# A change to a kernel

A Trainium2 kernel in raw Bass. Each change is traced through the code before it is run; then its result is given, and at the end why.

## The inputs

From the reference program:

~~~python
kernel_name = 'mk_adj_preln_d4_adj_r2_a3d23a'
~~~

The reference program's inputs, by name, type and shape:

~~~text
x: float32 [1354, 256]
adj: float32 [1354, 1354]
L0_gnn_W_sa: float32 [256, 256]
L0_gnn_a_sa: float32 [1, 512]
L0_gnn_W_gcnb: float32 [256, 256]
L0_gnn_b_gcnb: float32 [256]
L0_gnn_Wa: float32 [1, 512]
L0_gnn_ba: float32 [1]
L0_gnn_Wb: float32 [1, 512]
L0_gnn_bb: float32 [1]
L1_gnn_W: float32 [4, 64, 64]
L1_gnn_V: float32 [4, 2, 64, 1]
L1_gnn_enc_bn_gamma: float32 [256]
L1_gnn_enc_bn_beta: float32 [256]
L1_gnn_enc_mlp_W: float32 [256, 256]
L1_gnn_enc_mlp_b: float32 [256]
L1_gnn_enc_mlp_bn_gamma: float32 [256]
L1_gnn_enc_mlp_bn_beta: float32 [256]
L1_gnn_dec_mlp_W: float32 [256, 256]
L1_gnn_dec_mlp_b: float32 [256]
L1_gnn_dec_mlp_bn_gamma: float32 [256]
L1_gnn_dec_mlp_bn_beta: float32 [256]
L2_gnn_W: float32 [256, 256]
L2_gnn_b: float32 [256]
L3_gnn_weight: float32 [256, 256]
L3_gnn_bias: float32 [256]
~~~

## The kernel

This version passes the check below. Parts that the changes do not touch are left out, as marked.

~~~python
from contextlib import ExitStack
import concourse.bass as bass
from concourse import mybir
F32 = mybir.dt.float32
F16 = mybir.dt.float16
ALU = mybir.AluOpType
ACT = mybir.ActivationFunctionType
AX_X = mybir.AxisListType.X
ds = bass.ds
P = 128
LN_EPS = 1e-5
BN_EPS = 1e-6
# ... lines 13 to 15 left out
def gnn_stack(nc, x_in, adj_t, weights, blocks, cols, rows, out):
    N = out.shape[0]
    D = out.shape[1]
    T = -(-N // P)
    NP = T * P
    W = adj_t.shape[1]
    NC = 3
    C = W // NC
    LAST = N - (T - 1) * P
    F = D // P
    H = 4
# ... lines 27 to 29 left out
    (W_SA, W_SA_T, MLP_E, MLP_D, W_L2, W_L3) = range(6)
    (W_BD, W_BD_T) = range(2)
    (E_G, E_B, EM_B, EM_G, EM_BB, DM_B, DM_G, DM_BB) = range(8)
    R_GCNB, R_L2B, R_L3B, R_BA = 0, D, 2 * D, 3 * D
    NR = 3 * D + 2
    with ExitStack() as ctx:
        def sb(name, width, dt=F32):
            return ctx.enter_context(nc.sbuf_tensor("sb_" + name, [P, width], dt))
        def sem(name):
            return ctx.enter_context(nc.semaphore(name))
        at = sb("adj_t", T * W, F16)
# ... lines 41 to 45 left out
        s_acc = shared[:, T * D:T * D + NP]
        d_acc = shared[:, T * D + NP:T * D + NP + NP // 2].bitcast(F16)
        back = shared[:, 0:RING * W]
        ht = sb("ht", F * NP)
        ga = sb("ga", F * NP)
        gb = sb("gb", F * NP)
        rinv = sb("rinv", F * NP)
        frow = sb("frow", H * W)
# ... lines 54 to 61 left out
        rowv = sb("rowv", NR)
# ... lines 63 to 67 left out
        c1 = sb("c1", F * 8)
        f2 = sb("f2", H * T)
        ident = sb("ident", P)
        ones = sb("ones", P)
        ones16 = sb("ones16", 2, F16)
# ... lines 73 to 82 left out
        nodev = sb("nodev", 16 * T)
        bnst = sb("bnst", F * NC * 6)
        bnag = sb("bnag", F * 2)
        bnv = sb("bnv", F * 4)
# ... lines 87 to 97 stand in the diff
        spill = nc.dram_tensor("spill", [2 * T * P, W], F32, kind="Internal").ap()
        def fm(a, width=NP):
            return a[:, :].rearrange("p (f n) -> p f n", f=F)
        def chunks(a, f=0, width=NP):
            return a[:, f * width:f * width + W].rearrange("p (c n) -> p c n", c=NC)
        adj_ld = [sem(f"adj_loaded{j}") for j in range(T)]
# ... lines 104 to 109 stand in the diff
        consts = sem("consts_ready")
        stats_done = sem("stats_done")
        x_done = sem("x_done")
        lnvar = sem("ln_var")
        lnpow = sem("ln_pow")
        h_done = sem("h_done")
        h16_hi = sem("h_high_part")
        h16_done = sem("h16_done")
        tr_done = sem("transposed")
        tr_copied = sem("transposes_copied")
        dve_own = sem("dve_own")
        act_own = sem("act_own")
        pool_own = sem("pool_own")
        c0_mm, c0_copied, r3_mm, r3_copied, srow_mm, srow_copied = (
            sem("c0_mm"), sem("c0_copied"), sem("r3_mm"), sem("r3_copied"), sem("srow_mm"), sem("srow_copied"))
        cb_ready = sem("cb_ready")
        agg_done, agg_copied = sem("aggregated"), sem("aggregate_copied")
        tile_arg, tile_tanh, tile_exp, tile_masked, tile_used, tile_summed = (
            sem("tile_arg"), sem("tile_tanh"), sem("tile_exp"), sem("tile_masked"), sem("tile_used"), sem("tile_summed"))
# ... lines 129 to 136 stand in the diff
            sem("normalised"), sem("proj_mm"), sem("bn_var"), sem("bn_pow"), sem("bn_cols"), sem("affine_done"),
            sem("mlp_mm"), sem("mlp_min"), sem("mlp_act"), sem("mlp_sum"))
        sim_mm, sim_exp, nrm_done, nrm_pow, hn_done, hn_copied = (
            sem("sim_mm"), sem("sim_exp"), sem("norm_done"), sem("norm_pow"), sem("hn_done"), sem("hn_copied"))
        out_stored = sem("out_stored")
        f2_mm, f2_copied, c1_mm, dec_ready, hn_mm, hi_done, sq_done, bias_done, s3_mm = (
            sem("f2_mm"), sem("f2_copied"), sem("c1_mm"), sem("dec_ready"), sem("hn_mm"), sem("hi_done"),
            sem("sq_done"), sem("bias_done"), sem("s3_mm"))
# ... lines 145 to 147 left out
        landing = ([ring[:, k * W:(k + 1) * W] for k in range(RING)] + [tt[:, k * W:(k + 1) * W] for k in range(3)]
                   + [a[:, f * NP:f * NP + W] for a in (rinv, gb, ga) for f in range(F)])[:T]
        xb = shared[:, 0:T * D]
        PL = [(t, min(t + 6, T)) for t in range(0, T, 6)]
        saved, ring_saved, loaded = [sem("saved0"), sem("saved1")], sem("ring_saved"), [sem("loaded0"), sem("loaded1")]
        misc_mm, misc_read, frow_ready, rbc_ready, norm_dec = (
# ... lines 154 to 160 stand in the diff
        N0, NE, ND, N3 = T, H * T, 2 * T, T
        B0, BE, BD, B3 = 0, N0, N0 + NE, N0 + NE + ND
        block = ctx.enter_context(nc.Block())
        @block.sync
        def _(sp):
            for k in range(3):
                a, b = X_CUTS[k], X_CUTS[k + 1]
                sp.dma_start(x[:, a * D:b * D].rearrange("p (t d) -> p t d", d=D),
                             x_in[a * P:b * P, :].rearrange("(t p) d -> p t d", p=P)).then_inc(x_ld[k], 16)
            def load_w(dst, src, s):
                sp.dma_start(dst.rearrange("p (f n) -> p f n", f=F),
                             src.rearrange("(f p) n -> p f n", p=P)).then_inc(s, 16)
# ... lines 173 to 176 left out
            for j in range(T):
                sp.dma_start(landing[j], adj_t[j * P:(j + 1) * P, :]).then_inc(adj_ld[j], 16)
                if j == 1:
                    sp.dma_start(rowv[:, :], rows.partition_broadcast(P)).then_inc(w0_loaded, 16)
# ... lines 181 to 188 left out
            sp.sem_inc(ring_saved, BE)
            k = 0
            for hd in range(H):
                if hd % 2:
                    with sp.Fori(0, T) as j:
                        sp.wait_ge(tile_masked, BE + hd * T + j + 1)
                        sp.sem_inc(ring_saved, 1)
                    continue
                for j in range(T):
                    slot = (BE + hd * T + j) % RING
                    sp.wait_ge(tile_masked, BE + hd * T + j + 1)
                    sp.dma_start(spill[k * P:(k + 1) * P, :], ring[:, slot * W:(slot + 1) * W])\
                      .then_inc(saved[k % 2], 16)
                    if j:
                        sp.wait_ge(saved[(k - 1) % 2], 16 * ((k - 1) // 2 + 1))
                        sp.sem_inc(ring_saved, 1)
                    k += 1
                sp.wait_ge(saved[(k - 1) % 2], 16 * ((k - 1) // 2 + 1))
                sp.sem_inc(ring_saved, 1)
            for k in range(2 * T):
                if k >= 2:
                    sp.wait_ge(loaded[k % 2], 16 * (k // 2))
                if k >= RING:
                    sp.wait_ge(tile_used, BD + k - RING + 1)
# ... lines 213 to 219 stand in the diff
            sp.wait_ge(out_stored, 32)
        @block.gpsimd
        def _(pool):
            own = [0]
            def link(ins):
                own[0] += 1
                ins.then_inc(pool_own, 1)
                pool.wait_ge(pool_own, own[0])
# ... lines 228 to 232 left out
            pool.affine_select(out=epsv[:, T - 1:T], in_=epsv[:, T - 1:T], compare_op=ALU.is_ge, fill=0.0,
                               base=LAST - 1, pattern=[[0, 1]], channel_multiplier=-1).then_inc(consts, 1)
            pool.memset(ones[:, :], 1.0).then_inc(consts, 1)
            pool.memset(ones16[:, :], 1.0).then_inc(consts, 1)
            pool.memset(mhalf[:, :], -0.5).then_inc(consts, 1)
            for a, v in ((ga, 0.0), (gb, 0.0), (rinv, 1.0)):
                pool.memset(fm(a)[:, :, W:NP], v).then_inc(consts, 1)
# ... lines 240 to 242 left out
            def norm_power(layer):
                pool.wait_ge(lnvar, layer + 1)
                link(pool.tensor_tensor(rstd[:, :], lnt[:, 4 * T:5 * T], mhalf[:, :], ALU.pow))
                pool.tensor_tensor(nmr[:, :], lnt[:, 5 * T:6 * T], rstd[:, :], ALU.mult).then_inc(lnpow, 1)
# ... lines 247 to 310 left out
        def _(act):
            act.preload_act_table(ACT.Exp)
            act.wait_ge(consts, NCONST)
            def norm_apply(layer):
                act.wait_ge(lnpow, layer + 1)
                for t in range(T):
                    act.activation(h[:, t * D:(t + 1) * D], x[:, t * D:(t + 1) * D], ACT.Relu, bias=nmr[:, t:t + 1],
                                   scale=rstd[:, t:t + 1]).then_inc(h_done, 1)
            def copy_aggregate(done, count, dst):
                act.wait_ge(done, count)
                act.activation(chunks(dst), ps[:, 0:NC, 0:C], ACT.Copy).then_inc(agg_copied, 1)
            norm_apply(0)
            for k, (a, b) in enumerate(PL):
                act.wait_ge(h_done, b)
                act.activation(h_hi[:, a * D:b * D], h[:, a * D:b * D], ACT.Copy).then_inc(h16_hi, 1)
            for j in range(CD, T):
                if j == CD + 3:
                    act.wait_ge(srow_mm, 1)
                    act.activation(chunks(frow, 0, W), ps[:, 2:2 + NC, 0:C], ACT.Copy).then_inc(srow_copied, 1)
                act.wait_ge(adj_ld[j], 16)
                act.activation(at[:, j * W:(j + 1) * W], landing[j], ACT.Copy).then_inc(cast_act, 1)
            act.wait_ge(r3_copied, 4)
            def score_exp(j):
                act.wait_ge(tile_arg, j + 1)
                act.wait_ge(r3_copied, 4)
                act.activation(ring[:, ds((j % RING) * W, W)], tt[:, ds((j % 2) * W, W)], ACT.Exp,
                               bias=srt[:, ds(j, 1)], scale=-1.0).then_inc(tile_exp, 1)
# ... lines 338 to 341 left out
            act.wait_ge(xb_added, 2 * T)
            act.activation(gates, gates, ACT.Tanh, scale=0.5).then_inc(gate_tanh, 1)
            with act.Fori(0, T) as t:
                act.wait_ge(gate_attn, 1)
                act.activation(xb[:, ds(t * D, D)], xb[:, ds(t * D, D)], ACT.Copy,
                               scale=attn[:, ds(t + T, 1)]).then_inc(xb_scaled, 1)
            with act.Fori(RING, T) as j:
                act.wait_ge(tile_used, j - RING + 1)
# ... lines 350 to 360 stand in the diff
                               bias=f2[:, ds(head_of(m) * T + node_of(m), 1)], scale=0.5).then_inc(tile_tanh, 1)
            def exp(base, m):
                act.wait_ge(tile_tanh, base - BE + m + 1)
                act.wait_ge(tile_used, base + m - RING + 1)
                act.wait_ge(ring_saved, BE + NE if base == BD else base + m - RING + 1)
# ... lines 366 to 377 stand in the diff
                act.wait_ge(bn_cols, F * k + 1)
                act.activation(chunks(dst), src, ACT.Identity, bias=bnv[:, 2 * F:2 * F + 1],
                               scale=bnv[:, F:F + 1]).then_inc(aff_act, 1)
            def elu_exp_part(n, f, nbias, ready, count):
                e = frow[:, 2 * f * W:(2 * f + 1) * W]
                act.wait_ge(ready, count)
                act.activation(e.rearrange("p (c n) -> p c n", c=NC), ps[:, f * NC:(f + 1) * NC, 0:C], ACT.Relu,
                               bias=nbias, scale=-1.0).then_inc(elu_relu, 1)
                act.wait_ge(elu_relu, n + 1)
                act.activation(e, e, ACT.Exp, scale=-1.0).then_inc(elu_exp, 1)
            by_head = (lambda m: m // T, lambda m: m % T)
# ... lines 389 to 395 stand in the diff
            batch_affine(0, gb, ps[:, 0:NC, 0:C])
            act.wait_ge(ncol_ready, 1)
            for f in range(F):
                elu_exp_part(f, f, ncol[:, f:f + 1], mlp_mm, f + 1)
            batch_affine(1, ht, chunks(ga))
            for r in range(TR):
                act.wait_ge(tr_done, 2 * TR + r + 1)
                k = min(2, T - 2 * r) * D
                act.activation(h[:, 2 * r * D:2 * r * D + k], ps[:, 6 + r % 2, 0:k], ACT.Copy).then_inc(tr_copied, 1)
# ... lines 405 to 413 stand in the diff
                elu_exp_part(2 * F + f, f, ncol[:, 2 * F + f:2 * F + f + 1], mlp_mm, F + f + 1)
            batch_affine(2, ht, chunks(ga))
            norm_apply(2)
            for k, (a, b) in enumerate(PL):
# ... lines 418 to 436 stand in the diff
                               ACT.Copy).then_inc(hi_done, 1)
            with act.Fori(0, T) as j:
                act.wait_ge(tile_used, B3 + j - RING + 1)
                act.wait_ge(tile_summed, 2 * T + 1 + j - RING + 1)
                for c in range(NC):
                    act.wait_ge(sim_mm, NC * j + c + 1)
                    act.wait_ge(hi_done, TR)
                    act.activation(ring[:, ds(((B3 + j) % RING) * W + c * C, C)],
                                   psf[:, ds((6 + (j + c) % 2) * 512, C)], ACT.Exp).then_inc(sim_exp, 1)
            copy_aggregate(tile_used, B3 + T, ga)
        @block.vector
        def _(dve):
            own = [0]
            def link(ins):
                own[0] += 1
                ins.then_inc(dve_own, 1)
                dve.wait_ge(dve_own, own[0])
            def note(ins):
                own[0] += 1
                ins.then_inc(dve_own, 1)
            def row_stats(t):
                dve.bn_stats(stats[:, ds(t * 6, 6)], x[:, ds(t * D, D)]).then_inc(stats_done, 1)
            def norm_stats(layer):
                dve.wait_ge(stats_done, T * (layer + 1))
                s = stats[:, :].rearrange("p (t k) -> p k t", k=6)
                total, diff, m2, d2, var, nmean = (lnt[:, k * T:(k + 1) * T] for k in range(6))
                note(dve.tensor_tensor(total, s[:, 1], s[:, 4], ALU.add))
                note(dve.tensor_tensor(diff, s[:, 1], s[:, 4], ALU.subtract))
                link(dve.tensor_tensor(m2, s[:, 2], s[:, 5], ALU.add))
                note(dve.tensor_tensor(d2, diff, diff, ALU.mult))
                note(dve.tensor_scalar(nmean, total, -0.5, None, ALU.mult))
                link(dve.tensor_scalar(m2, m2, 1.0 / D, LN_EPS, ALU.mult, ALU.add))
                dve.scalar_tensor_tensor(var, d2, 0.25, m2, ALU.mult, ALU.add).then_inc(lnvar, 1)
            def copy_transposes(batch, dst):
                for r in range(TR):
                    dve.wait_ge(tr_done, batch * TR + r + 1)
                    k = min(2, T - 2 * r) * P
                    dve.tensor_copy(fm(dst)[:, :, 2 * r * P:2 * r * P + k],
                                    ps[:, 6 + r % 2, 0:F * 2 * P].rearrange("p (f n) -> p f n", f=F)[:, :, 0:k])\
                       .then_inc(tr_copied, 1)
# ... lines 477 to 482 stand in the diff
                    row_stats(t)
            norm_stats(0)
            def cast(j):
                dve.wait_ge(adj_ld[j], 16)
                dve.tensor_copy(at[:, j * W:(j + 1) * W], landing[j]).then_inc(cast_dve, 1)
# ... lines 488 to 521 left out
            def score_arg(j):
                dve.scalar_tensor_tensor(tt[:, ds((j % 2) * W, W)], frow[:, 0:W], sr99[:, ds(j, 1)],
                                         frow[:, W:2 * W], ALU.add, ALU.max).then_inc(tile_arg, 1)
            def mask(n, j):
                dve.wait_ge(tile_exp, n + 1)
                w = ring[:, ds((n % RING) * W, W)]
                dve.tensor_tensor(w, w, at[:, ds(j * W, W)], ALU.mult).then_inc(tile_masked, 1)
# ... lines 529 to 534 left out
            for t in range(T):
                dve.wait_ge(xb_mm, t + 1)
                dve.tensor_tensor(xb[:, t * D:(t + 1) * D], ps[:, 6 + t % 2, 0:D], rowv[:, R_GCNB:R_GCNB + D],
                                  ALU.add).then_inc(xb_added, 1)
                dve.tensor_tensor(gates.rearrange("p (k t) -> p t k", k=2)[:, t], ps[:, 6 + t % 2, D:DG],
                                  gab.rearrange("p (k t) -> p t k", k=2)[:, t], ALU.add).then_inc(xb_added, 1)
            dve.wait_ge(gate_tanh, 1)
            dve.tensor_scalar(attn, gates, 0.5, 0.5, ALU.mult, ALU.add).then_inc(gate_attn, 1)
# ... lines 543 to 546 left out
            link(dve.tensor_scalar(x[:, :], x[:, :], 0.5, None, ALU.add))
            copy_aggregate(tile_used, B0 + T, gb)
            dve.wait_ge(sums_mm, 1)
            link(dve.tensor_scalar(rs, ps[:, 6, 2 * T:3 * T], L0_EPS, None, ALU.add))
# ... lines 551 to 581 stand in the diff
            for hd in range(H):
                dve.tensor_scalar(cb[:, hd * P:(hd + 1) * P], ones[:, :],
                                  c1[:, (hd // 2) * 8 + 2 * hd:(hd // 2) * 8 + 2 * hd + 1], None, ALU.mult)\
# ... lines 585 to 593 left out
            dve.sem_inc(ncol_ready, 1)
            copy_transposes(1, ht)
            def misc(*name):
                u = MISC.index(name)
                dve.wait_ge(misc_mm, u + 1)
                return 6 + u % 2
            def copy_frow(hd):
                for c in range(NC):
                    b = misc("frow", hd, c)
                    a = hd * W + c * C
# ... lines 604 to 616 stand in the diff
            def copy_head(hd):
                b, pr = hd % 2, hd // 2
                mine, other = b * DH, (1 - b) * DH
                banks = ps[:, b * NC:(b + 1) * NC, 0:C]
                dve.wait_ge(tile_used, BE + (hd + 1) * T)
                dve.tensor_scalar(chunks(rinv, pr)[mine:mine + DH], banks[other:other + DH], 0.25, None,
                                  ALU.max).then_inc(head_copied, 1)
                if hd < H - 1:
                    dve.tensor_copy(chunks(ga, pr)[mine:mine + DH], banks[mine:mine + DH]).then_inc(head_copied, 1)
            def invert(pr):
                b = misc("sums", pr)
                link(dve.reciprocal(rcol[:, :], ps[:, b, 0:2 * T]))
                dve.sem_inc(misc_read, 1)
                dve.tensor_copy(rbc.rearrange("p (k d) -> p k d", d=DH),
                                rcol[:, :].unsqueeze(2).to_broadcast([P, 2 * T, DH])).then_inc(rbc_ready, 1)
            def normalise(pr):
                for c in range(NC):
# ... lines 634 to 636 left out
                    note(dve.tensor_copy(rinv[:, a:a + w], ps[:, b, 0:w]))
                    dve.tensor_tensor(ga[:, a:a + w], ga[:, a:a + w], ps[:, b, 0:w], ALU.mult)\
                       .then_inc(norm_ready, 1)
                    dve.wait_ge(norm_ready, NC * pr + c + 1)
                    dve.sem_inc(misc_read, 1)
            for hd in range(H):
                first = BE + hd * T
# ... lines 644 to 649 stand in the diff
                if hd == 2:
                    invert(0)
                masks(first, 5, 9)
# ... lines 653 to 655 left out
            def batch_stats(k, f, src, gamma, beta):
# ... lines 657 to 662 left out
                dve.tensor_scalar(rs_, var, BN_EPS, None, ALU.add).then_inc(bn_var, 1)
# ... lines 664 to 667 left out
            def batch_affine(k, dst, src):
                dve.wait_ge(bn_cols, F * k + 2)
                dve.tensor_scalar(chunks(dst, 1), src, bnv[:, F + 1:F + 2], bnv[:, 2 * F + 1:2 * F + 2],
                                  ALU.mult, ALU.add).then_inc(aff_dve, 1)
# ... lines 672 to 702 left out
            def average(q):
                dve.wait_ge(tile_used, BD + T * (q + 1))
                dve.tensor_tensor(chunks(ga, q), ps[:, q * NC:(q + 1) * NC, 0:C], chunks(rinv, q),
                                  ALU.mult).then_inc(norm_dec, 1)
            masks(BD, 0, T)
            masks(BD + T, 0, 3)
            average(0)
# ... lines 710 to 715 stand in the diff
            for f in range(F):
                elu(2 * F + f, f, 1, gb, ga, mlp_sum)
                dve.wait_ge(mlp_sum, F + f + 1)
                batch_stats(2, f, in_ga(f), DM_G, DM_BB)
            batch_affine(2, ht, chunks(ga, 1))
            for r in range(TR):
                dve.wait_ge(tr_done, 3 * TR + r + 1)
                a, b = 2 * r * D, min(2 * r + 2, T) * D
                dve.tensor_tensor(x[:, a:b], x[:, a:b], ps[:, 6 + r % 2, 0:b - a], ALU.add).then_inc(tr_copied, 1)
                if r:
                    dve.wait_ge(tr_copied, 3 * TR + r)
                    row_stats(2 * r - 2)
                    row_stats(2 * r - 1)
            dve.wait_ge(tr_copied, 4 * TR)
            for t in range(2 * TR - 2, T):
# ... lines 731 to 753 stand in the diff
                   .then_inc(sq_done, 1)
# ... lines 755 to 760 stand in the diff
                   .then_inc(hn_done, 1)
            for r in range(TR):
                dve.wait_ge(hi_done, r + 1)
                k = min(2, T - 2 * r)
                hi = fm(h_hi)[:, :, 2 * r * P:(2 * r + k) * P]
                dve.tensor_tensor(fm(h_lo)[:, :, 2 * r * P:(2 * r + k) * P],
                                  ps[:, 6 + r % 2, 0:F * 2 * P].rearrange("p (f n) -> p f n", f=F)[:, :, 0:k * P],
                                  hi, ALU.subtract).then_inc(tr_copied, 1)
# ... lines 769 to 774 stand in the diff
                dve.scalar_tensor_tensor(w, at[:, ds(j * W, W)], epsv[:, ds(j, 1)], w, ALU.add, ALU.mult)\
                   .then_inc(tile_masked, 1)
            dve.wait_ge(s3_mm, 1)
            link(dve.tensor_scalar(rs, ps[:, 6, 0:T], 1e-30, None, ALU.max))
            link(dve.reciprocal(rs, rs))
# ... lines 780 to 786 stand in the diff
                last.then_inc(np_done, 1)
        @block.tensor
        def _(pe):
            pe.wait_ge(consts, NCONST)
            def weight(i, f):
                return wt[:, (i * F + f) * D:(i * F + f + 1) * D]
            def to_feature_major(batch, src, ready, base, every=1):
                for r in range(TR):
                    pe.wait_ge(ready, base + min(2 * r + 2, T))
                    if r >= 2:
                        pe.wait_ge(tr_copied, batch * TR + r - 1)
                    for f in range(F):
                        for u in range(min(2, T - 2 * r)):
                            a = (2 * r + u) * D + f * P
                            last = pe.transpose(ps[:, 6 + r % 2, f * 2 * P + u * P:f * 2 * P + (u + 1) * P],
                                                src[:, a:a + P], ident[:, :])
                    last.then_inc(tr_done, 1)
# ... lines 804 to 811 stand in the diff
                        for f in range(F):
                            a = f * NP + (2 * r + u) * P
                            last = pe.transpose(ps[:, 6 + r % 2, u * D + f * P:u * D + (f + 1) * P],
                                                src[:, a:a + P], ident[:, :])
                    last.then_inc(tr_done, 1)
            def node_product(dst, src, t, rhs, n):
                for f in range(F):
                    last = pe.matmul(dst, src[:, f * NP + t * P:f * NP + (t + 1) * P], rhs(f)[:, 0:n],
                                     start=f == 0, stop=f == F - 1)
                return last
# ... lines 822 to 874 left out
            def sum_partitions(k, acc, column):
                for t in range(T):
                    last = pe.matmul(ps[:, 6, k * T + t:k * T + t + 1], acc[:, t * P:(t + 1) * P], column,
                                     start=True, stop=True)
                return last
            pe.wait_ge(wl0_loaded, 16 * NWL0)
            pe.wait_ge(r3_copied, 4)
            for t in range(T):
                if t >= 2:
                    pe.wait_ge(xb_added, 2 * (t - 1))
                node_product(ps[:, 6 + t % 2, 0:DG], ga, t, lambda f: wg[:, f * DG:(f + 1) * DG], DG)\
# ... lines 886 to 888 left out
            with pe.Fori(1, T - 2, 2) as j:
                tile(j, 1, False, False)
# ... lines 891 to 906 stand in the diff
                last = pe.matmul(ps[:, 0, pr * 8:pr * 8 + 8], wbd[:, (W_BD_T * F + pr) * P:(W_BD_T * F + pr + 1) * P],
                                 vb[:, pr * 8:(pr + 1) * 8], start=True, stop=True)
            last.then_inc(c1_mm, 1)
            to_feature_major(1, h, h_done, T)
            pe.wait_ge(cb_ready, F + H)
            pe.wait_ge(tr_copied, 2 * TR)
            def misc(*name):
                u = MISC.index(name)
                if u >= 2:
                    pe.wait_ge(misc_read, u - 1)
                return 6 + u % 2
            def make_frow(hd):
                pr = hd // 2
                for c in range(NC):
                    b = misc("frow", hd, c)
# ... lines 922 to 932 stand in the diff
                for t in range(T):
                    last = pe.matmul(ps[:, b, 2 * t:2 * t + 2], rinv[:, pr * NP + t * P:pr * NP + (t + 1) * P],
                                     pick[:, :], start=True, stop=True)
                last.then_inc(misc_mm, 1)
            def spread_inverse(pr):
                pe.wait_ge(rbc_ready, pr + 1)
                for c in range(NC):
# ... lines 940 to 943 left out
                    last.then_inc(misc_mm, 1)
            for hd in range(H):
# ... lines 946 to 948 left out
                def enc_tile(j, par, start, stop):
                    n = hd * T + j
                    pe.wait_ge(vs_ready, T + n + 1)
                    pe.wait_ge(tile_masked, BE + n + 1)
                    for c in range(NC):
                        last = pe.matmul(ps[:, b * NC + c, 0:C], vs[:, (b * 2 + par) * P:(b * 2 + par + 1) * P],
                                         ring[:, ds(((BE + n) % RING) * W + c * C, C)], start=start, stop=stop)
                    return last.then_inc(tile_used, 1)
                s = (hd * T) % 2
# ... lines 958 to 963 stand in the diff
                if hd == 2:
                    gather_sums(0)
                with pe.Fori(5, T - 2, 2) as j:
# ... lines 967 to 983 left out
            pe.wait_ge(head_copied, 2 * (H - 1))
# ... lines 985 to 999 left out
            for pr in range(2):
                def dec_tile(j, u, start, stop):
# ... lines 1002 to 1004 left out
                    pe.wait_ge(tile_masked, BD + n + 1)
# ... lines 1006 to 1026 left out
            mlp_part(MLP_D, 1, 0).then_inc(mlp_mm, 1)
            mlp_part(MLP_D, 0, 1)
            mlp_part(MLP_D, 1, 1).then_inc(mlp_mm, 1)
# ... lines 1030 to 1053 stand in the diff
                        pe.wait_ge(sim_exp, NC * j + c - 1)
                    else:
                        pe.wait_ge(sim_exp, NC * j + 1)
# ... lines 1057 to 1063 stand in the diff
                    last.then_inc(sim_mm, 1)
            def similarity_first():
                for c in range(NC):
# ... lines 1067 to 1085 left out
            tile(T - 1, 0, False, True)
            pe.wait_ge(tile_summed, 3 * T + 1)
            for t in range(T):
# ... lines 1089 to 1095 stand in the diff
    from concourse.bass_utils import run_bass_kernel_spmd
    a = {k: np.ascontiguousarray(v) for k, v in inputs.items()}
    n, d = a["x"].shape
    tiles = -(-n // P)
    width = -(-n // 3) * 3
    heads, dh = a["L1_gnn_W"].shape[:2]
    def zeros(*shape):
# ... lines 1103 to 1137 left out
~~~

## The check

Each version is built for the chip and then run in the instruction-level simulator with its race detector on. The run must end, and the outputs must be finite and agree with the reference within bounds. A version can fail by a data race, a semaphore race, a deadlock, NaN or inf, wrong values, a read of memory that it has not written, or a refusal by the build. The simulator fills memory that was never written with NaN and refuses most reads of bytes that still belong to an earlier tile. The race detector takes semaphore waits and drains, with what follows from them, as order. Queue order serves between TensorE's matmuls and transposes, except in the row-tile case below; on another engine it does not order a compute instruction's write after an earlier compute instruction's read, whatever the distance. It also counts as data races, when nothing orders them, two engines on one PSUM bank and 32-partition quadrant, reads included; two matmuls from different row tiles of one tiling mode into one bank and quadrant; and two Pool instructions in which different Q7 cores both read or both write the same 16 partitions, the cores being counted from each operand's start partition. A wait on an engine's compute instruction covers its earlier compute instructions. Most reads of SBUF or PSUM bytes last written under another tensor's name are refused, padding included.

## Change 1, to the kernel above

~~~diff
--- before.py
+++ after.py
@@ -87,11 +87,13 @@
         e_t = sb("e_t", 2 * D)
         cb = e_t
         e_q = sb("e_q", 2 * D)
+        e_pair = (e_t, e_q)
         ps = ctx.enter_context(nc.psum_tensor("ps", [P, 8, 512], F32))
-        gab, gates, attn, rs, ca, dinv, dmax, dinv1, srt, sr99, n2, nsum = (
+        gab, gates, attn, rs, ca, dinv, dmax, deg1, srt, sr99, n2, nsum, ndeg1 = (
             nodev[:, 0:2 * T], nodev[:, 2 * T:4 * T], nodev[:, 4 * T:6 * T], nodev[:, 6 * T:7 * T],
             nodev[:, 7 * T:8 * T], nodev[:, 8 * T:9 * T], nodev[:, 9 * T:10 * T], nodev[:, 10 * T:11 * T],
-            nodev[:, 11 * T:12 * T], nodev[:, 12 * T:13 * T], nodev[:, 13 * T:14 * T], nodev[:, 14 * T:15 * T])
+            nodev[:, 11 * T:12 * T], nodev[:, 12 * T:13 * T], nodev[:, 13 * T:14 * T], nodev[:, 14 * T:15 * T],
+            nodev[:, 15 * T:16 * T])
         psf = ps[:, :, :].rearrange("p b n -> p (b n)")
         TR = -(-T // 2)
         NCONST = 9
@@ -104,6 +106,7 @@
         cast_dve, cast_act = sem("adj_cast_by_vector"), sem("adj_cast_by_scalar")
         x_ld = [sem(f"x_loaded{k}") for k in range(3)]
         accs_zero = sem("accs_zero")
+        diag_added, diag_removed = sem("diagonal_added"), sem("diagonal_removed")
         xb_mm, xb_added, xb_scaled, sums_mm = sem("xb_mm"), sem("xb_added"), sem("xb_scaled"), sem("sums_mm")
         w_loaded = sem("w_loaded")
         w0_loaded, wl0_loaded = sem("w0_loaded"), sem("w_l0_loaded")
@@ -129,8 +132,8 @@
         vs_ready = sem("values_ready")
         gate_mm, gate_sum, gate_tanh, gate_attn, dinv_ready = (
             sem("gate_mm"), sem("gate_sum"), sem("gate_tanh"), sem("gate_attn"), sem("dinv_ready"))
-        np_mm, np_scaled, np_mixed, np_act, np_done = (
-            sem("node_product"), sem("node_scaled"), sem("node_mixed"), sem("node_act"), sem("node_done"))
+        np_mm, np_mixed, np_act, np_done = (
+            sem("node_product"), sem("node_mixed"), sem("node_act"), sem("node_done"))
         f_mm, f_even_copied, f_odd_copied = sem("f_mm"), sem("f_even_copied"), sem("f_odd_copied")
         head_copied = sem("head_copied")
         norm_ready, proj_mm, bn_var, bn_pow, bn_cols, aff_done, mlp_mm, mlp_min, mlp_act, mlp_sum = (
@@ -154,7 +157,9 @@
             sem("misc_mm"), sem("misc_read"), sem("frow_ready"), sem("rbc_ready"), sem("norm_dec"))
         num_copied, elu_relu, elu_exp, aff_act, aff_dve, ncol_ready = (
             sem("num_copied"), sem("elu_relu"), sem("elu_exp"), sem("aff_act"), sem("aff_dve"), sem("ncol_ready"))
-        MISC = ([("frow", 0, c) for c in range(NC)] + [("f2",)] + [("frow", 1, c) for c in range(NC)]
+        F2_PARTS = ((0, 0, 2), (0, 2, T), (1, 0, T))
+        MISC = ([("f2", 0)] + [("frow", 0, c) for c in range(NC)] + [("f2", 1)]
+                + [("frow", 1, c) for c in range(NC)] + [("f2", 2)]
                 + [("frow", 2, c) for c in range(NC)] + [("frow", 3, c) for c in range(NC)]
                 + [("sums", 0)] + [("spread", 0, c) for c in range(NC)]
                 + [("sums", 1)] + [("spread", 1, c) for c in range(NC)])
@@ -213,7 +218,7 @@
                 slot = k % RING
                 sp.dma_start(back[:, slot * W:(slot + 1) * W], spill[k * P:(k + 1) * P, :])\
                   .then_inc(loaded[k % 2], 16)
-            sp.wait_ge(np_done, 3 * T)
+            sp.wait_ge(np_done, 2 * TR + T)
             sp.dma_start(out[0:(T - 1) * P, :].rearrange("(t p) d -> p t d", p=P),
                          x[:, 0:(T - 1) * D].rearrange("p (t d) -> p t d", d=D)).then_inc(out_stored, 16)
             sp.dma_start(out[(T - 1) * P:N, :], x[0:LAST, (T - 1) * D:T * D]).then_inc(out_stored, 16)
@@ -350,11 +355,10 @@
                 act.wait_ge(tile_summed, T + j - RING + 1)
                 score_exp(j)
             copy_aggregate(tile_used, B0 + T, gb)
-            with act.Fori(0, T) as t:
-                act.wait_ge(np_mixed, t + 1)
-                act.wait_ge(gate_attn, 1)
-                act.activation(e_t[:, ds((t % 2) * D, D)], e_t[:, ds((t % 2) * D, D)], ACT.Tanh,
-                               scale=0.5).then_inc(np_act, 1)
+            for r in range(TR):
+                act.wait_ge(np_mixed, min(2 * r + 2, T))
+                e = e_pair[r % 2][:, 0:min(2, T - 2 * r) * D]
+                act.activation(e, e, ACT.Tanh, scale=0.5).then_inc(np_act, 1)
             norm_apply(1)
             def tanh(base, m, head_of, node_of):
                 act.activation(tt[:, ds((m % 3) * W, W)], frow[:, ds(head_of(m) * W, W)], ACT.Tanh,
@@ -366,12 +370,12 @@
                 act.wait_ge(f2_copied, 1)
                 act.activation(ring[:, ds(((base + m) % RING) * W, W)], tt[:, ds((m % 3) * W, W)], ACT.Exp,
                                scale=0.5).then_inc(tile_exp, 1)
-            def tiles(base, a, b, head_of, node_of):
+            def tiles(base, a, b, head_of, node_of, f2_parts):
                 with act.Fori(a, b) as m:
                     act.wait_ge(tile_exp, base + m - 1)
                     if base == BE:
                         act.wait_ge(frow_ready, NC * ((m + 1) // T) + NC)
-                    act.wait_ge(f2_copied, 1)
+                    act.wait_ge(f2_copied, f2_parts)
                     tanh(base, m + 1, head_of, node_of)
                     exp(base, m)
             def batch_affine(k, dst, src):
@@ -389,7 +393,9 @@
             act.wait_ge(frow_ready, NC)
             act.wait_ge(f2_copied, 1)
             tanh(BE, 0, *by_head)
-            tiles(BE, 0, NE - 1, *by_head)
+            tiles(BE, 0, 1, *by_head, 1)
+            tiles(BE, 1, 2 * T - 1, *by_head, 2)
+            tiles(BE, 2 * T - 1, NE - 1, *by_head, 3)
             exp(BE, NE - 1)
             act.wait_ge(tile_used, BE + NE)
             act.activation(chunks(ga, 1)[DH:P], ps[DH:P, NC:2 * NC, 0:C], ACT.Copy).then_inc(num_copied, 1)
@@ -405,9 +411,9 @@
             odd_heads = (lambda m: 2 * (m // T) + 1, lambda m: m % T)
             SPLIT = T + 6
             tanh(BD, 0, *odd_heads)
-            tiles(BD, 0, SPLIT, *odd_heads)
+            tiles(BD, 0, SPLIT, *odd_heads, 3)
             elu_exp_part(F, 0, 0.0, proj_mm, F + 1)
-            tiles(BD, SPLIT, ND - 1, *odd_heads)
+            tiles(BD, SPLIT, ND - 1, *odd_heads, 3)
             exp(BD, ND - 1)
             elu_exp_part(F + 1, 1, 0.0, proj_mm, F + 2)
             for f in range(F):
@@ -418,19 +424,13 @@
                 act.wait_ge(h_done, 2 * T + b)
                 act.activation(h_hi[:, a * D:b * D], h[:, a * D:b * D], ACT.Copy).then_inc(h16_hi, 1)
             copy_aggregate(agg_done, 2, ga)
-            with act.Fori(0, T) as t:
-                act.wait_ge(np_mm, T + t + 1)
-                act.wait_ge(np_mixed, T + t - 1)
-                act.wait_ge(dinv_ready, 1)
-                act.activation(e_q[:, ds((t % 2) * D, D)], psf[:, ds((t % 2) * 1024, D)], ACT.Copy,
-                               scale=dinv1[:, ds(t, 1)]).then_inc(np_scaled, 1)
             norm_apply(3)
             with act.Fori(0, T) as t:
                 act.wait_ge(hn_mm, t + 1)
-                act.wait_ge(tr_copied, 6 * TR)
+                act.wait_ge(tr_copied, 5 * TR)
                 act.activation(h[:, ds(t * D, D)], psf[:, ds((t % 2) * 512, D)], ACT.Copy).then_inc(hn_copied, 1)
             for r in range(TR):
-                act.wait_ge(tr_done, 6 * TR + r + 1)
+                act.wait_ge(tr_done, 5 * TR + r + 1)
                 k = min(2, T - 2 * r)
                 act.activation(fm(h_hi)[:, :, 2 * r * P:(2 * r + k) * P],
                                ps[:, 6 + r % 2, 0:F * 2 * P].rearrange("p (f n) -> p f n", f=F)[:, :, 0:k * P],
@@ -477,6 +477,11 @@
             def copy_aggregate(done, count, dst):
                 dve.wait_ge(done, count)
                 dve.tensor_copy(chunks(dst, 1), ps[:, NC:2 * NC, 0:C]).then_inc(agg_copied, 1)
+            def on_diagonal(values, done):
+                for j in range(T):
+                    d = at[:, j * W + j * P:j * W + min((j + 1) * P, W)]
+                    dve.scalar_tensor_tensor(d, ident[:, 0:d.shape[1]], values[:, j:j + 1], d, ALU.mult,
+                                             ALU.add).then_inc(done, 1)
             for k in range(3):
                 dve.wait_ge(x_ld[k], 16)
                 for t in range(X_CUTS[k], X_CUTS[k + 1]):
@@ -551,31 +556,35 @@
             link(dve.reciprocal(rs, rs))
             link(dve.tensor_tensor(ca, attn[:, 0:T], rs, ALU.mult))
             dve.wait_ge(xb_scaled, T)
-            def l0_mix(t):
-                dve.wait_ge(np_mm, t + 1)
-                dve.wait_ge(xb_scaled, T)
-                dve.scalar_tensor_tensor(e_t[:, ds((t % 2) * D, D)], psf[:, ds((t % 4) * 512, D)],
-                                         ca[:, ds(t, 1)], xb[:, ds(t * D, D)], ALU.mult, ALU.add)\
-                   .then_inc(np_mixed, 1)
-            def l0_add(t):
-                dve.wait_ge(np_act, t + 1)
-                dve.scalar_tensor_tensor(x[:, ds(t * D, D)], e_t[:, ds((t % 2) * D, D)], 0.5,
-                                         x[:, ds(t * D, D)], ALU.mult, ALU.add).then_inc(np_done, 1)
+            def l0_mix(r):
+                dve.wait_ge(np_mm, r + 1)
+                for u in range(min(2, T - 2 * r)):
+                    t = 2 * r + u
+                    dve.scalar_tensor_tensor(e_pair[r % 2][:, u * D:(u + 1) * D], ps[:, r % 4, u * D:(u + 1) * D],
+                                             ca[:, t:t + 1], xb[:, t * D:(t + 1) * D], ALU.mult, ALU.add)\
+                       .then_inc(np_mixed, 1)
+            def round_stats(r):
+                for t in range(2 * r, min(2 * r + 2, T)):
+                    row_stats(t)
             l0_mix(0)
-            l0_mix(1)
-            l0_add(0)
-            with dve.Fori(1, T - 1) as t:
-                dve.wait_ge(np_done, t)
-                l0_mix(t + 1)
-                row_stats(t - 1)
-                l0_add(t)
-            l0_add(T - 1)
+            for r in range(TR):
+                if r:
+                    dve.wait_ge(np_done, r)
+                if r + 1 < TR:
+                    l0_mix(r + 1)
+                if r:
+                    round_stats(r - 1)
+                a, k = 2 * r * D, min(2, T - 2 * r) * D
+                dve.wait_ge(np_act, r + 1)
+                dve.scalar_tensor_tensor(x[:, a:a + k], e_pair[r % 2][:, 0:k], 0.5, x[:, a:a + k], ALU.mult,
+                                         ALU.add).then_inc(np_done, 1)
             link(dve.tensor_scalar(dmax, ps[:, 6, 3 * T:4 * T], 1.0, None, ALU.max))
             link(dve.reciprocal(dinv, dmax))
-            dve.tensor_scalar(dinv1, dinv, 1.0, None, ALU.add).then_inc(dinv_ready, 1)
-            dve.wait_ge(np_done, T)
-            for t in (T - 2, T - 1):
-                row_stats(t)
+            note(dve.tensor_scalar(deg1, dmax, 1.0, None, ALU.add))
+            link(dve.tensor_scalar(ndeg1, dmax, -1.0, -1.0, ALU.mult, ALU.add))
+            dve.sem_inc(dinv_ready, 1)
+            dve.wait_ge(np_done, TR)
+            round_stats(TR - 1)
             norm_stats(1)
             dve.wait_ge(c1_mm, 1)
             link(dve.tensor_copy(c1[:, :], ps[:, 0, 0:F * 8]))
@@ -604,13 +613,17 @@
                     dve.tensor_copy(frow[:, a:a + C], ps[:, b, 0:C]).then_inc(frow_ready, 1)
                     dve.wait_ge(frow_ready, NC * hd + c + 1)
                     dve.sem_inc(misc_read, 1)
+            def copy_f2(k):
+                pr, t0, t1 = F2_PARTS[k]
+                b = misc("f2", k)
+                dve.tensor_scalar(f2[:, 2 * pr * T:2 * (pr + 1) * T].rearrange("p (h t) -> p h t", h=2)[:, :, t0:t1],
+                                  ps[:, b, 0:4 * (t1 - t0)].rearrange("p (t h s) -> p s h t", h=2, s=2)[:, 1],
+                                  0.5, None, ALU.mult).then_inc(f2_copied, 1)
+                dve.wait_ge(f2_copied, k + 1)
+                dve.sem_inc(misc_read, 1)
+            copy_f2(0)
             copy_frow(0)
-            b = misc("f2")
-            dve.tensor_scalar(f2[:, :].rearrange("p (h t) -> p h t", h=H),
-                              ps[:, b, 0:8 * T].rearrange("p (t h s) -> p s h t", t=T, h=H)[:, 1],
-                              0.5, None, ALU.mult).then_inc(f2_copied, 1)
-            dve.wait_ge(f2_copied, 1)
-            dve.sem_inc(misc_read, 1)
+            copy_f2(1)
             def masks(first, j0, j1):
                 with dve.Fori(j0, j1) as j:
                     mask(first + j, j)
@@ -644,6 +657,8 @@
                 masks(first, 0, 3)
                 if hd < H - 1:
                     copy_frow(hd + 1)
+                if hd == 0:
+                    copy_f2(2)
                 if hd:
                     copy_head(hd - 1)
                 masks(first, 3, 5)
@@ -710,6 +725,8 @@
             masks(BD + T, 3, 7)
             elu(F, 0, 0, None, gb, dec_ready)
             masks(BD + T, 7, T)
+            dve.wait_ge(tile_masked, BD + ND)
+            on_diagonal(deg1, diag_added)
             average(1)
             elu(F + 1, 1, 0, None, gb, dec_ready)
             dve.wait_ge(dec_ready, F)
@@ -731,23 +748,29 @@
                 row_stats(t)
             norm_stats(2)
             low_parts(1)
+            copy_aggregate(agg_done, 2, ga)
+            def l2_scale(r):
+                dve.wait_ge(np_mm, TR + r + 1)
+                for u in range(min(2, T - 2 * r)):
+                    dve.scalar_tensor_tensor(e_pair[r % 2][:, u * D:(u + 1) * D], ps[:, r % 4, u * D:(u + 1) * D],
+                                             dinv[:, 2 * r + u:2 * r + u + 1], rowv[:, R_L2B:R_L2B + D], ALU.mult,
+                                             ALU.add).then_inc(np_mixed, 1)
+            l2_scale(0)
+            for r in range(TR):
+                if r:
+                    dve.wait_ge(np_done, TR + r)
+                if r + 1 < TR:
+                    l2_scale(r + 1)
+                if r:
+                    round_stats(r - 1)
+                a, k = 2 * r * D, min(2, T - 2 * r) * D
+                dve.wait_ge(np_mixed, T + min(2 * r + 2, T))
+                dve.scalar_tensor_tensor(x[:, a:a + k], e_pair[r % 2][:, 0:k], 0.0, x[:, a:a + k], ALU.max,
+                                         ALU.add).then_inc(np_done, 1)
+            dve.wait_ge(np_done, 2 * TR)
+            round_stats(TR - 1)
+            norm_stats(3)
             copy_transposes(4, ht)
-            copy_aggregate(agg_done, 2, ga)
-            with dve.Fori(0, T) as t:
-                o = e_t[:, ds((t % 2) * D, D)]
-                dve.wait_ge(np_scaled, t + 1)
-                dve.scalar_tensor_tensor(o, psf[:, ds((t % 2) * 1024 + 512, D)], dinv[:, ds(t, 1)],
-                                         e_q[:, ds((t % 2) * D, D)], ALU.mult, ALU.add).then_inc(np_mixed, 1)
-                dve.wait_ge(np_mixed, T + t + 1)
-                dve.tensor_tensor(o, o, rowv[:, R_L2B:R_L2B + D], ALU.add).then_inc(np_act, 1)
-                dve.wait_ge(np_act, T + t + 1)
-                dve.scalar_tensor_tensor(x[:, ds(t * D, D)], o, 0.0, x[:, ds(t * D, D)], ALU.max, ALU.add)\
-                   .then_inc(np_done, 1)
-                dve.wait_ge(np_done, T + t + 1)
-                dve.wait_ge(dinv_ready, 1)
-                row_stats(t)
-            norm_stats(3)
-            copy_transposes(5, ht)
             with dve.Fori(0, T) as t:
                 dve.wait_ge(hn_copied, t + 1)
                 dve.tensor_tensor(gb[:, ds(t * D, D)], h[:, ds(t * D, D)], h[:, ds(t * D, D)], ALU.mult)\
@@ -755,6 +778,9 @@
             dve.wait_ge(sq_done, T)
             link(dve.tensor_reduce(n2, gb[:, 0:T * D].rearrange("p (t d) -> p t d", t=T), AX_X, ALU.add))
             dve.tensor_scalar(n2, n2, NORM_EPS * NORM_EPS, None, ALU.max).then_inc(nrm_done, 1)
+            dve.wait_ge(agg_done, 2)
+            dve.wait_ge(diag_added, T)
+            on_diagonal(ndeg1, diag_removed)
             dve.wait_ge(nrm_pow, 1)
             with dve.Fori(0, T) as t:
                 dve.tensor_scalar(ga[:, ds(t * D, D)], h[:, ds(t * D, D)], nsum[:, ds(t, 1)], None, ALU.mult)\
@@ -769,6 +795,7 @@
             with dve.Fori(0, T) as t:
                 dve.tensor_tensor(x[:, ds(t * D, D)], x[:, ds(t * D, D)], rowv[:, R_L3B:R_L3B + D], ALU.add)\
                    .then_inc(bias_done, 1)
+            dve.wait_ge(diag_removed, T)
             with dve.Fori(0, T) as j:
                 dve.wait_ge(sim_exp, NC * j + NC)
                 w = ring[:, ds(((B3 + j) % RING) * W, W)]
@@ -780,7 +807,7 @@
             copy_aggregate(tile_used, B3 + T, ga)
             dve.wait_ge(bias_done, T)
             for t in range(T):
-                dve.wait_ge(tr_done, 7 * TR + t // 2 + 1)
+                dve.wait_ge(tr_done, 6 * TR + t // 2 + 1)
                 a = (t % 2) * D
                 last = dve.scalar_tensor_tensor(x[:, t * D:(t + 1) * D], ps[:, 6 + (t // 2) % 2, a:a + D],
                                                 rs[:, t:t + 1], x[:, t * D:(t + 1) * D], ALU.mult, ALU.add)
@@ -804,8 +831,8 @@
             def to_node_major(batch, src):
                 for r in range(TR):
                     if r >= 2:
-                        if batch == 7:
-                            pe.wait_ge(np_done, 2 * T + 2 * (r - 1))
+                        if batch == 6:
+                            pe.wait_ge(np_done, 2 * TR + 2 * (r - 1))
                         else:
                             pe.wait_ge(tr_copied, batch * TR + r - 1)
                     for u in range(min(2, T - 2 * r)):
@@ -891,16 +918,19 @@
                 tile(j + 1, 0, False, False)
             tile(T - 2, 1, False, False)
             tile(T - 1, 0, False, True)
+            def node_products(src, i, read_before):
+                for r in range(TR):
+                    if r >= 4:
+                        pe.wait_ge(np_mixed, read_before + 2 * (r - 3))
+                    for u in range(min(2, T - 2 * r)):
+                        last = node_product(ps[:, r % 4, u * D:(u + 1) * D], src, 2 * r + u, lambda f: weight(i, f), D)
+                    last.then_inc(np_mm, 1)
+            pe.wait_ge(tile_summed, 2 * T)
+            pe.wait_ge(xb_added, 2 * T)
+            sum_partitions(2, s_acc, ones[:, 0:1])
+            sum_partitions(3, d_acc, ones16[:, 0:1]).then_inc(sums_mm, 1)
             pe.wait_ge(agg_copied, 4)
-            for t in range(T):
-                if t == 2:
-                    pe.wait_ge(tile_summed, 2 * T)
-                    pe.wait_ge(xb_added, 2 * T)
-                    sum_partitions(2, s_acc, ones[:, 0:1])
-                    sum_partitions(3, d_acc, ones16[:, 0:1]).then_inc(sums_mm, 1)
-                if t >= 4:
-                    pe.wait_ge(np_mixed, t - 3)
-                node_product(ps[:, t % 4, 0:D], gb, t, lambda f: weight(W_SA, f), D).then_inc(np_mm, 1)
+            node_products(gb, W_SA, 0)
             pe.wait_ge(w_loaded, 16 * NWR)
             pe.wait_ge(np_mixed, T)
             for pr in range(F):
@@ -922,11 +952,16 @@
                     pe.matmul(ps[:, b, 0:C], cb[:, hd * P:(hd + 1) * P],
                               ht[:, pr * NP + c * C:pr * NP + (c + 1) * C], start=True, stop=True)\
                       .then_inc(misc_mm, 1)
+            def make_f2(k):
+                pr, t0, t1 = F2_PARTS[k]
+                b = misc("f2", k)
+                for t in range(t0, t1):
+                    last = pe.matmul(ps[:, b, 4 * (t - t0):4 * (t - t0 + 1)], ht[:, pr * NP + t * P:pr * NP + (t + 1) * P],
+                                     c1[:, pr * 12:pr * 12 + 4], start=True, stop=True)
+                last.then_inc(misc_mm, 1)
+            make_f2(0)
             make_frow(0)
-            b = misc("f2")
-            for t in range(T):
-                last = node_product(ps[:, b, 8 * t:8 * t + 8], ht, t, lambda f: c1[:, f * 8:(f + 1) * 8], 8)
-            last.then_inc(misc_mm, 1)
+            make_f2(1)
             def gather_sums(pr):
                 pe.wait_ge(head_copied, 4 * pr + 4 if pr == 0 else 2 * H - 1)
                 b = misc("sums", pr)
@@ -958,6 +993,8 @@
                 enc_tile(0, s, True, False)
                 if hd < H - 1:
                     make_frow(hd + 1)
+                if hd == 0:
+                    make_f2(2)
                 with pe.Fori(1, 5, 2) as j:
                     enc_tile(j, 1 - s, False, False)
                     enc_tile(j + 1, s, False, False)
@@ -1030,24 +1067,19 @@
             pe.wait_ge(aff_act, 3)
             pe.wait_ge(aff_dve, 3)
             to_node_major(3, ht)
-            to_feature_major(4, h, h_done, 2 * T)
             pe.wait_ge(h16_done, 2 * len(PL))
+            pe.wait_ge(diag_added, T)
             aggregate(2)
             pe.wait_ge(agg_copied, 6)
+            node_products(ga, W_L2, T)
+            to_feature_major(4, h, h_done, 3 * T)
             pe.wait_ge(tr_copied, 5 * TR)
-            for t in range(T):
-                if t >= 2:
-                    pe.wait_ge(np_mixed, T + t - 1)
-                node_product(ps[:, 2 * (t % 2), 0:D], ht, t, lambda f: weight(W_L2, f), D)
-                node_product(ps[:, 2 * (t % 2) + 1, 0:D], ga, t, lambda f: weight(W_L2, f), D).then_inc(np_mm, 1)
-            to_feature_major(5, h, h_done, 3 * T)
-            pe.wait_ge(tr_copied, 6 * TR)
             for t in range(T):
                 if t >= 2:
                     pe.wait_ge(hn_copied, t - 1)
                 node_product(ps[:, t % 2, 0:D], ht, t, lambda f: weight(W_L3, f), D).then_inc(hn_mm, 1)
-            to_feature_major(6, ga, hn_done, 0)
-            pe.wait_ge(tr_copied, 7 * TR)
+            to_feature_major(5, ga, hn_done, 0)
+            pe.wait_ge(tr_copied, 6 * TR)
             def similarity(j):
                 for c in range(NC):
                     if c < 2:
@@ -1057,7 +1089,7 @@
                     pairs = [(a, b, f) for a, b in ((h_hi, h_hi), (h_hi, h_lo), (h_lo, h_hi)) for f in range(F)]
                     for k, (a, b, f) in enumerate(pairs):
                         if k == 0:
-                            pe.wait_ge(tr_copied, 7 * TR)
+                            pe.wait_ge(tr_copied, 6 * TR)
                         last = pe.matmul(psf[:, ds((6 + (j + c) % 2) * 512, C)], a[:, ds(f * NP + j * P, P)],
                                          b[:, f * NP + c * C:f * NP + (c + 1) * C], start=k == 0,
                                          stop=k == len(pairs) - 1)
@@ -1089,7 +1121,7 @@
                 last = pe.matmul(ps[:, 6, t:t + 1], s_acc[:, t * P:(t + 1) * P], ones[:, 0:1], start=True, stop=True)
             last.then_inc(s3_mm, 1)
             pe.wait_ge(agg_copied, 8)
-            to_node_major(7, ga)
+            to_node_major(6, ga)
 def kernel(**inputs):
     import numpy as np
     import concourse.bacc as bacc
~~~

### Trace

1. Hunks in order.
- `e_pair`, and `deg1`/`ndeg1` in `nodev[10T:11T]` and `nodev[15T:16T]`.
- New semaphores `diag_added` and `diag_removed`; `np_scaled` goes.
- `F2_PARTS` and a new `MISC` order.
- SP waits `np_done` at `2*TR+T`.
- ACT: tanh per pair of tiles, `tiles` with `f2_parts`, L2 scaling loop removed, transpose counts moved down one batch.
- DVE: `on_diagonal` on `at`, paired L0 mix and add, degree vectors, `copy_f2`, L2 rewritten on banks 0 to 3, removal of the diagonal.
- PE: `node_products` on banks 0 to 3, sums first, `make_f2`, batch 4 dropped and 5 to 7 renumbered.

2. Sizes. `tile(T - 1, 0, ...)` with parity loops makes T odd. `C` must fit a 512-word bank and `masks(first, 5, 9)` needs T of at least 9. T = 11, TR = 6 serves as the example. D = 256, since F = 2 is assumed by `ps[:, 6 + r % 2, u * D ...]`. `nodev` has `16 * T` columns, so `ndeg1` ends exactly at its edge; no SBUF is added.

3. L0 on PE. Sums now precede `agg_copied`. They write bank 6 after `tile_summed` 2T and `xb_added` 2T, so the xb reads of banks 6 and 7 are over. Could that stall? All L0 tiles are already issued, and DVE copies the aggregate before it waits on `sums_mm`; no cycle appears. Products then wait `agg_copied` 4, which frees banks 0 to 5.

4. Two products share one bank: columns 0–255 and 256–511. Does the second `start` damage the first? The Trainium skill's PSUM page says first_mm clears written-bits over the bank, not data. The first group has already finished both f, so its data stands. At r = 4, bank 0 returns after `np_mixed` ≥ 2, both reads of round 0; at r = 5 it needs 4. Correct.

5. L0 on DVE. `l0_mix(0)`, `l0_mix(1)`, then add 0 after `np_act` 1. At r = 1, `np_done` ≥ 1 precedes `l0_mix(2)`, which rewrites `e_t` read by add 0. At r = 5, `np_done` ≥ 5 precedes `round_stats(4)`; no further mix. The last round has one tile, k = 256. ACT waits `np_mixed` 2, 4, ..., 11. Totals are np_mixed = 11, np_mm = 6, np_done = 6. The later `cb` write into `e_t` follows `dve.wait_ge(np_done, TR)`.

6. Degree vectors. `dmax` is linked before its readers. `deg1` is noted and the `ndeg1` link waits for all counted DVE work. Both are visible before `sem_inc(dinv_ready, 1)`. No remaining printed line waits on `dinv_ready`, which is harmless.

7. `MISC`. Indices: f2 part 0 is 0, frow 0 is 1–3, part 1 is 4, frow 1 is 5–7, part 2 is 8. PE issues `make_f2(0)`, `make_frow(0)`, `make_f2(1)`, the first encoder tile, `make_frow(1)`, `make_f2(2)`. DVE copies in that same order. At u = 8 PE needs `misc_read` 7, index 6 read, bank 6 free. `sums` moves from index 13 to 15 and keeps its parity.

8. `c1[:, pr * 12:pr * 12 + 4]`: pr = 1 takes 12–15, and `cb` reads `(hd // 2) * 8 + 2 * hd` = 12 for head 2, so the columns agree. Is the other feature block needed? Each c1 block comes from one `wbd` block, and `make_frow` also uses only its own pair. The construction of `vb` is left out; the printed use supports zeros elsewhere. Output columns are (t, h, s), and `[:, 1]` leaves [h, t], matching the f2 slice.

9. f2 readers. `tiles(BE, 0, 1)` issues tanh(1), which needs t = 1: part 0 covers t = 0, 1. m = 1 to 20 issues tanh 2 to 21, heads 0 and 1, under count 2. m = 21 issues tanh(22), head 2, under count 3. Does count 3 wait on something later? `copy_f2(2)` needs only the first three masks and frow 1, which ACT produces earlier. No deadlock.

10. Diagonal algebra. Old: (h W)(1 + 1/d) + (A h W)/d + b. New: ((A + (d+1) I) h W)/d + b. These are equal. `at` is fp16. `d_acc` is itself an fp16 accumulator, which points to small integer degrees. Integers to 2048 are exact, so adding and then subtracting restores `at`. The last slice ends at `min((j + 1) * P, W)`, so it stays in its tile's columns.

11. Ordering of `at`. The add follows `dve.wait_ge(tile_masked, BD + ND)`, T + 4T + 2T, every mask so far. Pool's degree sums were over before `sums_mm`. PE waits `diag_added` T before `aggregate(2)`. Removal waits `agg_done` 2 and `diag_added` T; L3 waits `diag_removed` T. Operands are SBUF, all start at partition 0, with a [P,1] fp32 scalar, which is legal.

12. L2. `aggregate(2)` still waits `h16_done` and the affine counts, so dropping the transposes removes no needed h order. Products wait `agg_copied` 6; r = 4 needs np_mixed 11 + 2. `l2_scale(r)` waits np_mm 6 + r + 1. `l2_scale(r + 1)` rewrites the pair buffer only after `np_done` TR + r, the add of round r − 1. The add waits its own `np_mixed` T + min(2r + 2, T). It writes x after `low_parts(1)`, which follows ACT's `h16_hi` and so `norm_apply(2)`'s x reads; the body of `low_parts` is left out. Totals reach np_done 12, np_mixed 22.

13. L3. Batch 4 waits `h_done` 3T + 2 onward, which follows `norm_stats(3)`, so banks 6 and 7 and banks 0 to 3 were read. ACT's `norm_apply(3)` overwrites h after lnpow 4, past `low_parts`. `copy_transposes(4, ht)` brings tr_copied to 5TR; ACT and PE wait 5TR. Batch 5 ends at 6TR, which similarity waits on. Batch 6 waits np_done 2TR + 2 at r = 2, tiles 0 and 1, and SP waits 2TR + T = 23. All counts match.

14. Unseen lines: Pool's middle and some DVE helpers. Whether any waits on an old `np_done` count cannot be read here; no printed line does.

15. The riskiest new access is the in-place edit of `at` and its undoing; `dve.wait_ge(tile_masked, BD + ND)`, `pe.wait_ge(diag_added, T)`, the removal's waits on `agg_done` 2 and `diag_added` T, and `dve.wait_ge(diag_removed, T)` close it. The renumbered counts agree on every engine. No fault was found, so the change should pass.

Verdict before the run: it passes the check (chance of passing: 84 in 100).

### Result

The version passed the check.

## Why change 1 passed

A near version failed with a data race:

~~~text
RaceCondition: Single-core race (core 0)
WRITE(sb_adj_t) without proper synchronization with prior op READ(sb_adj_t) which is DVE instruction #285, but this WRITE is only synchronized with DVE instructions through #283.
Prior Instruction I-2274 : DVE TensorTensor out=[dt.float32@sb_ring_set:R[DVE_tmp_2283][[5424, 128], [1, 1356]]] in=[dt.float32@sb_ring_set:R[DVE_tmp_2283][[5424, 128], [1, 1356]], dt.float16@sb_adj_t_set:R[DVE_tmp_2289][[14916, 128], [1, 1356]]] op=AluOpType.mult  update:S[tile_masked]++1
[cut]
~~~

From that version to this one:

~~~diff
--- before.py
+++ after.py
@@ -726,4 +726,5 @@
             elu(F, 0, 0, None, gb, dec_ready)
             masks(BD + T, 7, T)
+            dve.wait_ge(tile_masked, BD + ND)
             on_diagonal(deg1, diag_added)
             average(1)
~~~

The change edits `at` in place. `on_diagonal(deg1, diag_added)` writes fp16 adjacency bytes that the decoder masks have just read as `at[:, ds(j * W, W)]`. Both run on the Vector engine, and the check's stated rule is that queue order there does not order a write after an earlier read. The line that closes the gap is `dve.wait_ge(tile_masked, BD + ND)`. With rows of 14916 and 1356 elements in the message, T is 11, so the wait is for 55 + 22 = 77, every mask issued so far.

The near version differs by that line alone. Its message names a TensorTensor multiply reading `sb_adj_t` and incrementing `tile_masked`, which is a mask, as instruction #285. The later write was synchronized only through #283. The writer is cut from the message, but the added wait stands directly before `on_diagonal(deg1, diag_added)`, the first printed write to `at` after the decoder masks, and it alone removes the race.

The other side is ordered by `pe.wait_ge(diag_added, T)` before `aggregate(2)`. The removal is ordered by the DVE waits on `agg_done` and `diag_added`, and the L3 reads by `dve.wait_ge(diag_removed, T)`. Removing any of these others was not run.

On a chip. No chip run of this version is shown, and a pass in the simulator leaves that open.

The trace in hindsight. The forecast was right. Step 11 decided it: it took the in-place write of `at`, quoted the wait on `tile_masked` and counted T + 4T + 2T, which is 77 with T = 11. The near run fails exactly without that wait. One clause of step 9 is false: ACT produces the exponentials that the masks read, but frow 1 is made by PE in `make_frow(1)` and copied by DVE in `copy_frow(1)`. The conclusion of that step, no deadlock, stands. T = 11, chosen as an example, is confirmed by 14916 / 1356. Steps 8, 11, 12 and 14 rested on left-out lines (`vb`, Pool's degree sums, the body of `low_parts`, Pool's middle), and step 10 inferred small integer degrees from the fp16 accumulator; the pass settles these for the checker and these inputs only.

To carry over. When a change adds an in-place Vector write to a buffer that earlier Vector instructions read, look for a semaphore wait covering the last of those reads, because the race detector does not take queue order for it.
